# A change to a kernel

A Trainium2 kernel in raw Bass for eight cores. Each change is traced through the code before it is run; then its result is given, and at the end why.

## The inputs

From the reference program:

~~~python
kernel_name = 'mk_seq_preln_d1_jaxref_1024_3f6bd9'
def setup_inputs(seed: int = 0):
    np.random.seed(seed)
    _w = jnp.asarray
    def _L0_attn_setup():
        import jax, jax.numpy as jnp
        import numpy as np
        import math
        DK = 1024
        key = jax.random.key(seed)
        k1, k2 = jax.random.split(key)
        x = jax.random.normal(k1, (4, 2048, 1024), dtype=jnp.float32)
        W = jax.random.normal(k2, (1024, 3 * DK), dtype=jnp.float32) * (1.0 / math.sqrt(1024))
        b = jnp.zeros((3 * DK,), dtype=jnp.float32)
        return {'x': x, 'W': W, 'b': b}
    _L0_attn_in = _L0_attn_setup()
    def _L0_ffn_setup():
        import jax, jax.numpy as jnp
        import numpy as np
        D = 1024
        F = 1024
        E = 8
        K = 2
        B, T = (2, 2048)
        def _moe_forward(x, router_w, w1, w2, shared_gate_up, shared_down, shared_gate_w):
            b, t, d = x.shape
            xf = x.reshape(-1, d)
            n = xf.shape[0]
            logits = xf @ router_w
            probs = jax.nn.softmax(logits, axis=-1)
            topw, topi = jax.lax.top_k(probs, K)
            combine = jnp.zeros((n, E), dtype=probs.dtype).at[jnp.arange(n)[:, None], topi].add(topw)
            h = jax.nn.silu(jnp.einsum('nd,edf->nef', xf, w1))
            ye = jnp.einsum('nef,efd->ned', h, w2)
            routed = jnp.einsum('ne,ned->nd', combine, ye)
            gu = xf @ shared_gate_up
            gate, up = (gu[:, :F], gu[:, F:])
            shared = jax.nn.silu(gate) * up @ shared_down
            shared = jax.nn.sigmoid(xf @ shared_gate_w) * shared
            return (routed + shared).reshape(b, t, d)
        key = jax.random.key(seed)
        ks = jax.random.split(key, 7)
        std = 0.02
        x = jax.random.normal(ks[0], (B, T, D), dtype=jnp.float32)
        router_w = jax.random.normal(ks[1], (D, E), dtype=jnp.float32) * std
        w1 = jax.random.normal(ks[2], (E, D, F), dtype=jnp.float32) * std
        w2 = jax.random.normal(ks[3], (E, F, D), dtype=jnp.float32) * std
        shared_gate_up = jax.random.normal(ks[4], (D, 2 * F), dtype=jnp.float32) * std
        shared_down = jax.random.normal(ks[5], (F, D), dtype=jnp.float32) * std
        shared_gate_w = jax.random.normal(ks[6], (D, 1), dtype=jnp.float32) * std
        return {'x': x, 'router_w': router_w, 'w1': w1, 'w2': w2, 'shared_gate_up': shared_gate_up, 'shared_down': shared_down, 'shared_gate_w': shared_gate_w}
    _L0_ffn_in = _L0_ffn_setup()
    _d = {
        "L0_attn_x": _L0_attn_in["x"],
        "L0_attn_W": _L0_attn_in["W"],
        "L0_attn_b": _L0_attn_in["b"],
        "L0_ffn_router_w": _L0_ffn_in["router_w"],
        "L0_ffn_w1": _L0_ffn_in["w1"],
        "L0_ffn_w2": _L0_ffn_in["w2"],
        "L0_ffn_shared_gate_up": _L0_ffn_in["shared_gate_up"],
        "L0_ffn_shared_down": _L0_ffn_in["shared_down"],
        "L0_ffn_shared_gate_w": _L0_ffn_in["shared_gate_w"],
    }
    _x0 = _d["L0_attn_x"]
    _d["L0_attn_x"] = jax.random.normal(jax.random.fold_in(jax.random.key(seed), 1), (2, 8192, 1024), dtype=_x0.dtype)
    del _x0
    return _d
~~~

## The kernel

This version passes the check below. Parts that the changes do not touch are left out, as marked.

~~~python
import numpy as np
import concourse.bass as bass
import concourse.mybir as mybir
from concourse.bass_utils import run_bass_kernel_spmd
F32 = mybir.dt.float32
BF16 = mybir.dt.bfloat16
U32 = mybir.dt.uint32
AF = mybir.ActivationFunctionType
ALU = mybir.AluOpType
AX = mybir.AxisListType
D = 1024
NT = 16
NKB = 8
SEQ = 8192
NEG_BIG = -9.0e15
EPS = 1e-5
# ... lines 17 to 22 stand in the diff
TILE_OF = [(s % STREAMS) * (NS // STREAMS) + s // STREAMS for s in range(NS)]
UNITS = [(kb, t) for kb in range(NKB) for t in range(2 * kb, NT)]
NU = len(UNITS)
FIRST = {kb: UNITS.index((kb, 2 * kb)) for kb in range(NKB)}
LAST = {kb: UNITS.index((kb, NT - 1)) for kb in range(NKB)}
PROJECT_AT = {1: 1, 3: 2, 4: 3, 5: 4, 7: 5, 8: 6, 9: 7}
FILLERS = {73: [(0, 0)], 74: [(0, 1), (0, 2)], 75: [(1, 0)], 76: [(1, 1)], 77: [(1, 2)], 78: [(2, 0), (2, 1)], 79: [(2, 2)]}
def halves(x):
    kb, t = UNITS[x]
# ... lines 32 to 36 left out
    def wait_ge(self, sem, value):
        if value > self.seen.get(id(sem), 0):
            self.seen[id(sem)] = value
            self.e.wait_ge(sem, value)
class Job:
    def __init__(self, name, row, key, xn, xt):
        self.name, self.row, self.key, self.xn, self.xt = name, row, key, xn, xt
        self.next = None
        self.load_no = self.stats_no = self.norm_no = self.turn_no = None
def build_program():
# ... lines 47 to 70 left out
    O = [at(f"O{t}", 1024, F32, 4096 * t) for t in range(NT)]
    QT = at("QT", 8 * 2048, BF16, 65536)
    XT = [at("XT0", 8192, BF16, 98304), at("XT1", 8192, BF16, 131072)]
    XN = [at("XN0", 8192, BF16, 114688), at("XN1", 8192, BF16, 147456)]
    M = at("M", 8192, BF16, 163840)
    WV = at("WV", 8192, BF16, 163840)
    xr = at("xr", 1024, F32, 188416)
    P = [at(f"P{i}", 1024, BF16, 192512 + 2048 * i) for i in range(NP)]
    PT = [at(f"PT{i}", 1024, BF16, 200704 + 2048 * i) for i in range(3)]
    mask = at("mask", 512, BF16, 206848)
    bvr = at("bvr", 512, BF16, 207872)
    sel = [at(f"sel{i}", 128, BF16, 208896 + 256 * i) for i in range(2)]
    small_at = [209408]
# ... lines 84 to 89 stand in the diff
    def small(name, cols, dty=F32):
        nbytes = (cols * (2 if dty == BF16 else 4) + 31) // 32 * 32
        t = at(name, cols, dty, small_at[0])
        small_at[0] += nbytes
        return t
    WQT = at("WQT", 8192, BF16, 0)
    WKT = at("WKT", 8192, BF16, 16384)
    bvs = at("bvs", 512, F32, 204800)
    HB = at("HB", 8 * 2048, BF16, 98304)
# ... lines 99 to 109 left out
    WGU.append(WGU[3])
    SG = [at(f"SG{i}", 512, BF16, 204800 + 1024 * i) for i in range(2)]
    eps = small("eps", 1)
    ones = small("ones", 128, BF16)
    bqk_sb = small("bqk_sb", 16)
    bqk_bf = small("bqk_bf", 16, BF16)
    bb = small("bb", 8)
    bb_bf = small("bb_bf", 8, BF16)
    u_sb = small("u_sb", 8)
# ... lines 119 to 128 stand in the diff
    lb = small("lb", 4)
    ebias = small("ebias", 4)
    corr = small("corr", 4)
    lsum = small("lsum", 4)
    invl = small("invl", 2)
    rwg = small("rwg", 72, BF16)
    const = small("const", 145)
    iota8, io16, lt8 = const[:, 0:8], const[:, 8:24], const[:, 24:88]
    tile_of, pcol, trash, tokid = const[:, 88:127], const[:, 127:128], const[:, 128:129], const[:, 129:145]
# ... lines 138 to 167 left out
    po = [psum("po0"), psum("po1")]
    bank = [sp[0][:, 0:512], sp[0][:, 512:1024], sp[1][:, 0:512], sp[1][:, 512:1024],
            po[0][:, 0:512], po[0][:, 512:1024], po[1][:, 0:512], po[1][:, 512:1024]]
    ring = bank[4:8]
    ring_bf = [v.bitcast(BF16) for v in ring]
    S = nc.alloc_semaphore
    def many(name, k):
        return [S(f"{name}{i}") for i in range(k)]
    d_bqk, d_mask, d_const, d_rw, d_bv = S("d_bqk"), S("d_mask"), S("d_const"), S("d_rw"), S("d_bv")
# ... lines 177 to 183 stand in the diff
    d_cast = S("d_cast")
    d_rows = many("d_rows", 3)
    d_xg = many("d_xg", 3)
    d_sum = many("d_sum", 3)
    s_m, s_uw = S("s_m"), S("s_uw")
    s_pj, s_sq, s_qk, s_av = S("s_pj"), S("s_sqm"), S("s_qk"), S("s_av")
    s_wv, s_lg, s_gu, s_dp = S("s_wv"), S("s_lg"), S("s_gu"), S("s_dp")
    s_rk, s_tx, s_g1, s_th, s_g2 = S("s_rk"), S("s_tx"), S("s_g1"), S("s_th"), S("s_g2")
    s_tn, s_pt, s_at, s_xf = S("s_tn"), S("s_pt"), S("s_at"), S("s_xf")
    v_const, v_sel, v_bv, v_bqk = S("v_const"), S("v_sel"), S("v_bv"), S("v_bqk")
    v_m, v_uw, v_st, v_mv, v_nb = S("v_m"), S("v_uw"), S("v_st"), S("v_mv"), S("v_nb")
    v_qt, v_sq, v_mk, v_mx, v_nm, v_o = S("v_qt"), S("v_sq"), S("v_mk"), S("v_mx"), S("v_nm"), S("v_o")
# ... lines 196 to 202 stand in the diff
    xn_at = lambda z, j: XN[z][:, j * 1024:(j + 1) * 1024]
    xt_at = lambda z, j: XT[z][:].rearrange("p (h d n) -> p h d n", h=2, d=8)[:, j // 4, :,
                                                                             (j % 4) * 128:(j % 4) * 128 + 128]
    xo_at = lambda t: XT[1][:, (t // 2 % 4) * 2048:(t // 2 % 4) * 2048 + 2048].rearrange(
        "p (d n) -> p d n", d=8)[:, :, (t % 2) * 128:(t % 2) * 128 + 128]
    qt_cols = lambda t: QT[:].rearrange("p (d n) -> p d n", d=8)[:, :, t * 128:t * 128 + 128]
    kv, own = {}, {}
    for j in range(8):
        kv[0, j] = Job(("kv", 0, j), j * 128, ("O", 8 + j), xn_at(0, j), xt_at(0, j))
    own_keys = [("x", 0), ("x", 1)] + [("O", t) for t in range(8, 16)] + [("x", 0), ("x", 1), ("O", 15), ("O", 14)]
    for t in range(2, 16):
        own[t] = Job(("own", t), (t // 2) * 1024 + (t % 2) * 512, own_keys[t - 2], xn_at(1, (t - 2) % 8), xo_at(t))
# ... lines 215 to 235 stand in the diff
            if i < len(jobs):
                out_.append(("stats", jobs[i]))
            if 0 <= i - 1 < len(jobs):
                out_.append(("norm", jobs[i - 1]))
            if 0 <= i - 2 < len(jobs):
                out_.append(("turn", jobs[i - 2]))
        return out_
    START = in_steps([kv[0, j] for j in range(4)])
    MORE = in_steps([kv[0, j] for j in range(4, 8)] + [own[2], own[3]])
    RETIRE = {}
    for t in range(NT):
        x0 = 15 + t if t < 2 else UNITS.index((t // 2, t)) + 3
# ... lines 248 to 250 left out
        RETIRE.setdefault(x0 + 3, []).append(("xf", t))
        RETIRE.setdefault(x0 + 4, []).append(("c", t))
        RETIRE.setdefault(x0 + 5, []).append(("d", t))
    NX = max(RETIRE) + 1
    for x in RETIRE:
        RETIRE[x].sort(key=lambda v: ("d", "c", "xf", "b", "at", "a").index(v[0]))
    NORMS = {x: [] for x in range(NX)}
    first_steps = in_steps([own[t] for t in range(4, NT)])
    last_steps = in_steps([kv[1, j] for j in range(8)])
    for x in range(NU):
        kb = UNITS[x][0]
        if kb == 0:
            n = -(-len(first_steps) // max(1, 8 - x)) if first_steps else 0
            NORMS[x] += first_steps[:n]
            first_steps = first_steps[n:]
            if x >= 8:
                n = -(-len(last_steps) // max(1, 15 - x))
                NORMS[x] += last_steps[:n]
                last_steps = last_steps[n:]
        elif kb < NKB - 1:
            f, l = FIRST[kb], LAST[kb]
            if x == f + 1:
                steps = in_steps([kv[kb + 1, j] for j in range(8)])
            if x > f:
                end = l if l - f <= 3 else l - 1
# ... lines 276 to 281 stand in the diff
    loads = {}
    retire_stats, retire_norm, p_no, ring_no = {}, {}, {}, {}
    def count_steps(steps):
        for what, jb in steps:
            if what == "stats":
                jb.stats_no = counts["stats"]
                counts["stats"] += 1
            elif what == "norm":
                jb.norm_no = counts["norm"]
                counts["norm"] += 1
    def count_turn(jb):
        jb.turn_no = counts["turn"]
        counts["turn"] += 1
        ring_no["tn", jb.name] = len(ring_no)
    def count_project(p):
        for d2 in range(8):
            ring_no["pj", p, d2] = len(ring_no)
        ring_no["sq", p] = len(ring_no)
    count_steps(START)
    count_steps(MORE)
    for what, jb in START:
        if what == "turn":
            count_turn(jb)
    for what, jb in MORE:
        if what == "turn":
            count_turn(jb)
            if jb is kv[0, 4]:
# ... lines 309 to 314 stand in the diff
            ring_no["pt", x - 1] = len(ring_no)
        if 0 <= x - 2 < NU:
            for h in range(2):
                ring_no["av", x - 2, h] = len(ring_no)
        if x < NU:
            p_no["soft", x] = len(p_no)
        for what, t in RETIRE.get(x, []):
            if what == "a":
                p_no["a", t] = len(p_no)
            elif what == "b":
                for h in range(2):
                    ring_no["wv", t, h] = len(ring_no)
                retire_stats[t], retire_norm[t] = counts["stats"], counts["norm"]
                counts["stats"] += 1
                counts["norm"] += 1
            else:
# ... lines 331 to 339 stand in the diff
        jb.load_no = loads[jb.key] = loads.get(jb.key, 0) + 1
    norm_of_stats = {jb.stats_no: jb.norm_no for jb in [*kv.values(), *own.values()]}
    norm_of_stats |= {retire_stats[t]: retire_norm[t] for t in range(NT)}
    p_users = list(p_no)
    ring_users = list(ring_no)
    def normed(jb):
# ... lines 346 to 351 stand in the diff
        return s_av, 2 * LAST[kb] + 2
    def projected(p):
        return s_sq, p + 1
    def pt_done(x):
        return v_pt, x + 1
    def at_done(t):
        return a_at, t + 1
    def xf_done(t):
        return v_xf, t + 1
# ... lines 361 to 365 left out
    def ring_emptied(n):
# ... lines 367 to 372 left out
        if kind in ("av", "wv"):
            return {"av": v_o, "wv": v_r}[kind], 2 * i + ring_users[n][2] + 1
        if kind == "tn":
            return turned((kv if i[0] == "kv" else own)[i[1:] if i[0] == "kv" else i[1]])
        if kind in ("lg", "rk"):
            return v_rt, RT * i + {"lg": 1, "rk": 16}[kind]
        return {"sq": v_sq, "pt": v_pt, "at": a_at, "xf": v_xf}[kind], i + 1
# ... lines 380 to 385 left out
    def co(x):
        return x - FIRST[1] + 1
    def previous(x):
        kb, t = UNITS[x]
        return UNITS.index((kb - 1, t))
    last_of_tile = [UNITS.index((t // 2, t)) for t in range(NT)]
    def sync_program(e):
        w = Once(e)
        def load(jb):
            e.dma_start(out=stage[jb.key][:], in_=xkv[jb.row:jb.row + 128, :]).then_inc(d_stage[jb.key], 16)
        def load_next(jb):
            if jb.next is not None:
                w.wait_ge(*normed(jb))
                load(jb.next)
        def load_xr(t):
            row = (t // 2) * 1024 + (t % 2) * 512
            if t > 0:
                w.wait_ge(v_r, 2 * t)
            e.dma_start(out=xr[:], in_=xkv[row:row + 128, :]).then_inc(d_xr, 16)
        e.dma_start(out=bqk_sb[:], in_=bqk).then_inc(d_bqk, 16)
        for j in range(4):
            load(kv[0, j])
# ... lines 408 to 411 left out
        for j in range(4, 8):
            load(kv[0, j])
        load(own[2])
        load(own[3])
        w.wait_ge(v_const, 3)
        for i in range(4):
            e.dma_start(out=bvs[32 * i:32 * i + 1, :], in_=bvh[:, (i % 2) * 512:(i % 2) * 512 + 512]).then_inc(d_bv, 16)
        w.wait_ge(v_const, 5)
        e.dma_start(out=xs_rows.rearrange("(e r) c -> e r c", e=8)[:, 0, :], in_=XF[0][0:8, :]).then_inc(d_bv, 16)
        for what, jb in START + MORE:
            if what == "norm":
                load_next(jb)
        for x in range(NX):
            if PROJECT_AT.get(x) == 7:
                load_xr(0)
# ... lines 427 to 442 stand in the diff
        e.wait_ge(d_out, 16 * NT)
    def pool_program(e):
        w = Once(e)
        def load_gu(fc):
            e.dma_start(out=WGU[fc][:], in_=wguh[fc]).then_inc(d_gu[fc if fc < 7 else 3], 16)
        last_row = e.to_reg(1023)
        def cast_piece(n):
            ex, c = n // 8, n % 8
            src, dst = (w1p, wb1) if c < 4 else (w2p, wb2)
            c = c % 4 * 2048
            e.dma_start(out=dst[ex * 128:ex * 128 + 128, c:c + 2048], in_=src[ex][:, c:c + 2048]).then_inc(d_cast, 16)
        def scatter_rows(t):
            w.wait_ge(v_rt, RT * (t + 1))
            w.wait_ge(a_xn, retire_norm[t] + 1)
# ... lines 457 to 487 left out
        for x in range(NX):
            if PROJECT_AT.get(x) == 7:
                w.wait_ge(*projected(7))
                e.dma_start(out=WV[:], in_=wvh).then_inc(d_wv, 16)
            if x - 2 == LAST[6]:
# ... lines 493 to 495 left out
            for what, t in RETIRE.get(x, []):
                if what == "d":
# ... lines 498 to 504 left out
        w.wait_ge(*normed(kv[7, 6]))
        w.wait_ge(*normed(kv[7, 7]))
        w.wait_ge(v_r, 2 * NT)
        for n in range(len(p_users) - NP, len(p_users)):
            w.wait_ge(*p_read(n))
        e.dma_start(out=DW[:], in_=dwh).then_inc(d_dw, 16)
# ... lines 511 to 530 left out
        w.wait_ge(d_out, 16 * NT)
# ... lines 532 to 541 left out
        for s in range(NS - 3, NS):
            e.wait_ge(d_sum[s % 3], 16 * (s // 3 + 1))
    def vector_program(e):
        w = Once(e)
        def stats(buf, n, sem, value):
            z = n % 4
            w.wait_ge(sem, value)
            w.wait_ge(*stats_free(n))
            e.bn_stats(out=st[z][:, 0:6], in_=buf[:, 0:512])
# ... lines 551 to 567 stand in the diff
                i = ring_no["pj", p, d2] % 4
                w.wait_ge(s_pj, 8 * p + d2 + 1)
                e.tensor_scalar(out=QT[:, d2 * 2048 + p * 256:d2 * 2048 + p * 256 + 256], in0=ring[i][:, 0:256],
                                scalar1=u_sb[:, d2:d2 + 1], scalar2=None, op0=ALU.add).then_inc(v_qt, 1)
            w.wait_ge(s_sq, p + 1)
            w.wait_ge(v_uw, 3)
            e.tensor_scalar(out=s_q[:, 2 * p:2 * p + 2], in0=ring[ring_no["sq", p] % 4][:, 0:2], scalar1=b0[:], scalar2=None,
                            op0=ALU.add).then_inc(v_sq, 1)
        def softmax(x):
            kb, t = UNITS[x]
# ... lines 578 to 598 left out
        def turned_p(x):
# ... lines 600 to 605 left out
            e.tensor_copy(PT[x % 3][:, 0:n], ring_bf[ring_no["pt", x] % 4][:, 0:n]).then_inc(v_pt, 1)
        def turned_xf(t):
            w.wait_ge(s_xf, t + 1)
            w.wait_ge(s_wv, 2 * t + 2)
            e.tensor_copy(qt_cols(t), ring_bf[ring_no["xf", t] % 4].rearrange("p (d n) -> p d n", d=8)).then_inc(v_xf, 1)
        def av(x):
            kb, t = UNITS[x]
            z = x % 4
            for h in range(2):
                i = ring_no["av", x, h] % 4
                w.wait_ge(s_av, 2 * x + h + 1)
                dst = O[t][:, h * 512:h * 512 + 512]
                if kb == 0:
                    w.wait_ge(s_uw, 3)
                    if t >= 8:
                        users = [jb for jb in [*kv.values(), *own.values()] if jb.key == ("O", t)]
                        for jb in users:
                            w.wait_ge(*normed(jb))
                    e.tensor_copy(dst, ring[i]).then_inc(v_o, 1)
                else:
                    w.wait_ge(a_co, co(x))
                    w.wait_ge(v_o, 2 * previous(x) + h + 1)
                    e.scalar_tensor_tensor(out=dst, in0=dst, scalar=corr[:, z:z + 1], in1=ring[i],
                                           op0=ALU.mult, op1=ALU.add).then_inc(v_o, 1)
# ... lines 630 to 632 left out
                w.wait_ge(a_ab, t - 1)
            e.reciprocal(invl[:, t % 2:t % 2 + 1], den[:, t:t + 1]).then_inc(v_iv, 1)
        def retire_b(t):
            for h in range(2):
                i = ring_no["wv", t, h] % 4
                dst = O[t][:, h * 512:h * 512 + 512]
                w.wait_ge(s_wv, 2 * t + h + 1)
                w.wait_ge(d_xr, 16 * (t + 1))
                w.wait_ge(a_ab, t + 1)
# ... lines 642 to 648 stand in the diff
            row = XF[t % 3][:].bitcast(F32)
            w.wait_ge(s_lg, t + 1)
            if t > 1:
                w.wait_ge(v_rt, RT * (t - 1))
            e.tensor_copy(lg[i][:], ring[ring_no["lg", t] % 4][:, 0:9]).then_inc(v_rt, 1)
            w.wait_ge(v_rt, k + 1)
            e.max(m8[i][:], lg[i][:, 0:8]).then_inc(v_rt, 1)
            w.wait_ge(v_rt, k + 2)
            e.tensor_scalar(out=rsm[i][:, 0:1], in0=m8[i][:, 0:1], scalar1=-1.0, scalar2=None,
                            op0=ALU.mult).then_inc(v_rt, 1)
# ... lines 659 to 676 left out
            e.tensor_scalar(out=row[:, 513:515], in0=e3[i][:, 0:2], scalar1=rsm[i][:, 2:3], scalar2=None,
                            op0=ALU.mult).then_inc(v_rt, 1)
# ... lines 679 to 685 left out
        def retire_d(t):
# ... lines 687 to 691 left out
            counted = ring[ring_no["rk", t] % 4]
# ... lines 693 to 695 left out
            e.tensor_tensor(out=picked[i][:].rearrange("p (k e) -> p k e", k=2),
                            in0=oh[i][:].rearrange("p (k e) -> p k e", k=2),
                            in1=pos[i][:].unsqueeze(1).to_broadcast([128, 2, 8]), op=ALU.mult).then_inc(v_rt, 1)
# ... lines 699 to 701 left out
            e.scalar_tensor_tensor(out=places[:, 2 * t:2 * t + 2], in0=ixf[i][:], scalar=float(PLACES), in1=rank[i][:],
                                   op0=ALU.mult, op1=ALU.add).then_inc(v_rt, 1)
        def tables():
# ... lines 705 to 718 left out
            e.tensor_tensor(out=b1_[:, 0:64].rearrange("p (e k) -> p e k", e=8),
                            in0=n_tiles[:].unsqueeze(1).to_broadcast([128, 8, 8]),
                            in1=lt8.rearrange("p (e k) -> p e k", e=8), op=ALU.mult).then_inc(v_tab, 1)
# ... lines 722 to 733 left out
            e.tensor_scalar(out=widx[:, 0:3], in0=es[:, 0:3], scalar1=128.0, scalar2=pcol, op0=ALU.mult,
                            op1=ALU.add).then_inc(v_tab, 1)
            e.tensor_scalar(out=tmp2[:, 3:NS], in0=es[:, 3:NS], scalar1=128.0, scalar2=pcol, op0=ALU.mult,
                            op1=ALU.add).then_inc(v_tab, 1)
            w.wait_ge(v_tab, 11)
            e.scalar_tensor_tensor(out=widx[:, 3:NS], in0=same[:, 3:NS], scalar=65536.0, in1=tmp2[:, 3:NS],
                                   op0=ALU.mult, op1=ALU.add).then_inc(v_tab, 1)
            e.tensor_tensor(out=se(b0_), in0=by_e(iota8), in1=by_s(es[:]), op=ALU.is_equal).then_inc(v_tab, 1)
            w.wait_ge(v_tab, 13)
            e.tensor_tensor(out=se(b1_), in0=se(b0_), in1=by_e(tile0[:]), op=ALU.mult).then_inc(v_tab, 1)
# ... lines 744 to 746 left out
            e.tensor_tensor(out=se(b1_), in0=se(b0_), in1=by_e(run[:]), op=ALU.mult).then_inc(v_tab, 1)
# ... lines 748 to 750 left out
            e.tensor_scalar(out=row_of[:], in0=of_tile[:], scalar1=128.0, scalar2=pcol, op0=ALU.mult,
# ... lines 752 to 759 left out
            e.scalar_tensor_tensor(out=xidx[:], in0=es[:], scalar=float(PLACES), in1=row_of[:], op0=ALU.mult,
                                   op1=ALU.add).then_inc(v_tab, 1)
        def row_facts(s):
            g = XG[s % 3][:].bitcast(F32)
            w.wait_ge(d_xg[s % 3], 16 * (s // 3 + 1))
            e.scalar_tensor_tensor(out=tmp2[:, 2 * s:2 * s + 1], in0=g[:, 515:516], scalar=es[:, s:s + 1], in1=g[:, 513:514],
                                   op0=ALU.is_equal, op1=ALU.mult)
            e.scalar_tensor_tensor(out=tmp2[:, 2 * s + 1:2 * s + 2], in0=g[:, 512:513], scalar=trash, in1=valid[:, s:s + 1],
                                   op0=ALU.subtract, op1=ALU.mult).then_inc(v_rf, 1)
# ... lines 769 to 782 left out
        def gate_up(fc, g):
# ... lines 784 to 789 left out
            e.tensor_tensor(out=HB[:, fc * 2048 + g * 512:fc * 2048 + g * 512 + 512], in0=SG[n % 2][:],
                            in1=sp[n % 2][:, 512:1024], op=ALU.mult).then_inc(v_hb, 1)
# ... lines 792 to 804 left out
        e.tensor_tensor(out=bb[:], in0=bqk_sb[:, 0:8], in1=bqk_sb[:, 8:16], op=ALU.mult).then_inc(v_bqk, 1)
        w.wait_ge(v_bqk, 2)
        e.tensor_copy(bb_bf[:], bb[:]).then_inc(v_bqk, 1)
        norm_steps(START)
        for b in range(0, 8, 2):
            w.wait_ge(s_m, b + 1)
            e.tensor_scalar(out=M[:, b * 1024:b * 1024 + 512], in0=bank[b], scalar1=1.0 / 32.0, scalar2=None,
                            op0=ALU.mult).then_inc(v_m, 1)
        for b in range(0, 8, 2):
            w.wait_ge(s_m, 8 + b + 1)
            e.tensor_scalar(out=M[:, b * 1024 + 512:b * 1024 + 1024], in0=bank[b % 4], scalar1=1.0 / 32.0, scalar2=None,
                            op0=ALU.mult).then_inc(v_m, 1)
# ... lines 817 to 821 left out
        e.tensor_scalar(out=u_sb[:], in0=bank[0][:, 0:8], scalar1=1.0 / 32.0, scalar2=None, op0=ALU.mult).then_inc(v_uw, 1)
        e.tensor_scalar(out=w_bf[:], in0=bank[1][:, 0:8], scalar1=1.0 / 32.0, scalar2=None, op0=ALU.mult).then_inc(v_uw, 1)
        w.wait_ge(s_uw, 3)
        e.tensor_scalar(out=b0[:], in0=bank[2][:, 0:1], scalar1=1.0 / 32.0, scalar2=None, op0=ALU.mult).then_inc(v_uw, 1)
        norm_steps(MORE[:6])
        project(0)
        norm_steps(MORE[6:])
        for x in range(NX):
            if x < NU:
# ... lines 831 to 833 left out
            if 0 <= x - 1 < NU:
                turned_p(x - 1)
            if 0 <= x - 2 < NU:
                av(x - 2)
            for what, t in RETIRE.get(x, []):
                if what != "at":
                    {"a": retire_a, "b": retire_b, "xf": turned_xf, "c": retire_c, "d": retire_d}[what](t)
            for fc, g in FILLERS.get(x, []):
                gate_up(fc, g)
            norm_steps(NORMS[x])
        tables()
        for n in range(sum(map(len, FILLERS.values())), 32):
            gate_up(*gu_order[n])
# ... lines 847 to 852 stand in the diff
                for s in range(2):
                    row_facts(s)
                    turned_x(s)
        for s in range(NS):
            if s + 2 < NS:
                row_facts(s + 2)
            turned_h(s)
            if s + 2 < NS:
                turned_x(s + 2)
    def scalar_program(e):
        w = Once(e)
        def norm(buf, dst, n, no, sem, value):
            z = n % 4
            w.wait_ge(v_mv, n + 1)
            w.wait_ge(v_const, 1)
# ... lines 868 to 876 stand in the diff
                    continue
                kind, b = jb.name[0], jb.name[1]
                gone = (v_const, 1)
                if kind == "own" and b >= 10:
                    gone = (s_tn, own[b - 8].turn_no + 1)
                elif kind == "kv" and b == 1:
                    gone = (s_tn, own[jb.name[2] + (10 if jb.name[2] < 6 else 2)].turn_no + 1)
# ... lines 884 to 893 stand in the diff
                    w.wait_ge(*projected(b // 2 - 4))
                if kind == "kv" and b == 1:
                    w.wait_ge(*projected(7))
                if kind == "kv" and b > 1:
                    w.wait_ge(*block_done(b - 2))
                    if jb.name[2] >= 4:
                        w.wait_ge(*normed(kv[b, 2]))
                        w.wait_ge(*normed(kv[b, 3]))
                e.activation(out=jb.xt, in_=ring_bf[ring_no["tn", jb.name] % 4].rearrange("p (d n) -> p d n", d=8),
                             func=AF.Identity).then_inc(a_tn, 1)
        def turned_at(t):
            w.wait_ge(s_at, t + 1)
            w.wait_ge(s_qk, last_of_tile[t] + 1)
            e.activation(out=qt_cols(t), in_=ring_bf[ring_no["at", t] % 4].rearrange("p (d n) -> p d n", d=8),
                         func=AF.Identity).then_inc(a_at, 1)
        def project(p):
            w.wait_ge(v_uw, 1)
            for d2 in range(1, 8, 2):
                i = ring_no["pj", p, d2] % 4
                w.wait_ge(s_pj, 8 * p + d2 + 1)
                e.activation(out=QT[:, d2 * 2048 + p * 256:d2 * 2048 + p * 256 + 256], in_=ring[i][:, 0:256],
                             func=AF.Identity, bias=u_sb[:, d2:d2 + 1]).then_inc(a_qt, 1)
        def softmax(x):
            kb, t = UNITS[x]
# ... lines 918 to 922 left out
            e.activation(out=ebias[:, z:z + 1], in_=new, func=AF.Identity, bias=s_q[:, t:t + 1]).then_inc(a_eb, 1)
# ... lines 924 to 927 left out
            e.activation(out=P[p_no["soft", x] % NP][:, 0:n], in_=sp[j][:, 0:n], func=AF.Exp, bias=ebias[:, z:z + 1],
                         accum_out=lsum[:, z:z + 1]).then_inc(a_ex, 1)
            if kb > 0:
                w.wait_ge(v_o, 2 * (x - 4) + 2)
                e.activation(out=corr[:, z:z + 1], in_=old, func=AF.Exp, scale=-1.0, bias=new).then_inc(a_co, 1)
# ... lines 933 to 935 left out
                e.activation(out=den[:, t:t + 1], in_=den[:, t:t + 1], func=AF.Identity, scale=corr[:, z:z + 1],
                             bias=lsum[:, z:z + 1]).then_inc(a_dn, 1)
            else:
                w.wait_ge(a_ex, x + 1)
                e.activation(out=den[:, t:t + 1], in_=lsum[:, z:z + 1], func=AF.Identity).then_inc(a_dn, 1)
        def retire_a(t):
# ... lines 942 to 944 left out
            e.activation(out=P[p_no["a", t] % NP][:], in_=O[t][:], func=AF.Identity,
                         scale=invl[:, t % 2:t % 2 + 1]).then_inc(a_ab, 1)
        def retire_b(t):
            norm(O[t], xf_rows[t % 3], retire_stats[t], retire_norm[t], *rows_scattered(t))
        def retire_c(t):
            i = t % 2
            w.wait_ge(v_rt, RT * t + 3)
            e.activation(out=pe8[i][:], in_=lg[i][:, 0:8], func=AF.Exp, bias=rsm[i][:, 0:1], accum_out=rsm[i][:, 1:2])
            e.activation(out=e3[i][:, 0:2], in_=m8[i][:, 0:2], func=AF.Exp, bias=rsm[i][:, 0:1])
            e.activation(out=e3[i][:, 2:3], in_=lg[i][:, 8:9], func=AF.Exp, scale=-1.0).then_inc(a_rt, 1)
        def gate(fc, g):
            n = gu_no[fc, g]
            w.wait_ge(s_gu, 2 * n + 1)
            if n >= 2:
                w.wait_ge(v_hb, n - 1)
            w.wait_ge(s_av, 2 * NU)
            w.wait_ge(*pt_done(NU - 1))
            e.activation(out=SG[n % 2][:], in_=sp[n % 2][:, 0:512], func=AF.Silu).then_inc(a_sg, 1)
        norm_steps(START)
        for b in range(1, 8, 2):
# ... lines 965 to 980 stand in the diff
                project(PROJECT_AT[x])
            for what, t in RETIRE.get(x, []):
                if what in ("a", "at", "b", "c"):
                    {"a": retire_a, "at": turned_at, "b": retire_b, "c": retire_c}[what](t)
# ... lines 985 to 991 stand in the diff
        for s in range(NS + 1):
            if s < NS:
                for h in range(2):
                    w.wait_ge(s_g1, 2 * s + h + 1)
                    if s >= 2:
                        w.wait_ge(s_th, s - 1)
                    e.activation(out=HS[s % 2][:, h * 512:h * 512 + 512], in_=bank[h], func=AF.Silu).then_inc(a_h, 1)
            if s >= 1:
# ... lines 1000 to 1003 left out
                e.activation(out=YB[(s - 1) % 3][:], in_=po[(s - 1) % 2][:], func=AF.Identity,
                             scale=coef[:, s - 1:s]).then_inc(a_y, 1)
    def tensor_program(e):
        w = Once(e)
        def project(p):
            if p == 0:
                jobs = [kv[0, 0], kv[0, 4]]
# ... lines 1011 to 1013 left out
            else:
                jobs = [own[2 * p], own[2 * p + 1]]
# ... lines 1016 to 1020 left out
            w.wait_ge(*turned(jobs[0]))
            w.wait_ge(*turned(jobs[1]))
            for d2 in range(8):
                n = ring_no["pj", p, d2]
# ... lines 1025 to 1029 left out
            n = ring_no["sq", p]
            w.wait_ge(*ring_emptied(n - 4))
            w.wait_ge(v_uw, 2)
            for a in range(2):
                for d in range(8):
                    mm = e.matmul(ring[n % 4][:, a:a + 1], lhs(d, a), w_bf[:, d:d + 1], start=(d == 0), stop=(d == 7))
            mm.then_inc(s_sq, 1)
        def turn(n, rows, k, done):
            w.wait_ge(d_const, 32)
            w.wait_ge(*ring_emptied(n - 4))
# ... lines 1040 to 1050 stand in the diff
        def turn_at(t):
            w.wait_ge(a_ab, t + 1)
            turn(ring_no["at", t], P[p_no["a", t] % NP], 8, s_at)
        def turn_xf(t):
            w.wait_ge(a_xn, retire_norm[t] + 1)
            turn(ring_no["xf", t], xf_rows[t % 3], 8, s_xf)
        def qk(x):
            kb, t = UNITS[x]
            j = x % 2
            if x == 0:
                w.wait_ge(v_uw, 3)
            elif x == 1:
# ... lines 1063 to 1067 left out
            for h in range(halves(x)):
                for i in range(4):
                    w.wait_ge(*turned(kv[kb, h * 4 + i]))
# ... lines 1071 to 1074 left out
        def av(x):
            kb, t = UNITS[x]
            nch = 4 * halves(x)
            w.wait_ge(*pt_done(x))
            for i in range(nch):
                w.wait_ge(*normed(kv[kb, i]))
            for h in range(2):
                n = ring_no["av", x, h]
# ... lines 1083 to 1088 left out
        def retire_b(t):
            w.wait_ge(*at_done(t))
            w.wait_ge(d_wv, 16)
            w.wait_ge(v_bv, 2)
            w.wait_ge(v_sel, 6)
            for h in range(2):
                n = ring_no["wv", t, h]
# ... lines 1096 to 1100 left out
        def retire_c(t):
            w.wait_ge(*xf_done(t))
            w.wait_ge(d_rw, 16)
            n = ring_no["lg", t]
# ... lines 1105 to 1109 left out
        def retire_d(t):
            w.wait_ge(v_rt, RT * t + 7)
            w.wait_ge(d_const, 32)
            n = ring_no["rk", t]
# ... lines 1114 to 1155 left out
        def gate_up(fc, g):
            n = gu_no[fc, g]
            w.wait_ge(d_gu[fc if fc < 7 else 3], 32 if fc == 7 else 16)
            if n < 2:
                w.wait_ge(a_ex, NU - 1 + n)
# ... lines 1161 to 1173 left out
                mm = e.matmul(bank[b], WQT[:, c * 1024 + b * 128:c * 1024 + b * 128 + 128],
                              WKT[:, c * 1024:c * 1024 + 512], start=(c == 0), stop=(c == 7))
                if c == 7:
                    mm.then_inc(s_m, 1)
        for b in range(8):
            w.wait_ge(a_m if b % 2 else v_m, b // 2 + 1 if b < 4 else b // 2 + 3)
            for c in range(8):
                w.wait_ge(d_wk[c], 16)
                mm = e.matmul(bank[b % 4], WQT[:, c * 1024 + b * 128:c * 1024 + b * 128 + 128],
# ... lines 1183 to 1189 stand in the diff
        w.wait_ge(v_const, 2)
        for o, W_, s0 in ((0, WKT, 0), (1, WQT, 8)):
            for d in range(8):
                for c in range(8):
                    mm = e.matmul(bank[o][:, d:d + 1], W_[:, c * 1024 + d * 128:c * 1024 + d * 128 + 128],
                                  bqk_bf[:, s0 + c:s0 + c + 1], start=(c == 0), stop=(c == 7))
            mm.then_inc(s_uw, 1)
# ... lines 1197 to 1208 stand in the diff
                turn_p(x - 1)
            if 0 <= x - 2 < NU:
                av(x - 2)
            for what, t in RETIRE.get(x, []):
                if what != "a":
# ... lines 1214 to 1220 stand in the diff
            w.wait_ge(*ring_emptied(n))
        w.wait_ge(d_dw, 16)
        for t in range(NT):
            j = t % 2
            if t >= 2:
                w.wait_ge(v_y, t - 1)
            for fc in range(8):
                w.wait_ge(v_hb, gu_no[fc, t // 4] + 1)
            for fc in range(8):
# ... lines 1230 to 1265 left out
def _mask_for(c):
# ... lines 1267 to 1269 left out
    for n, s in enumerate(_tiles(c)):
        if s == c:
            m[:, n * 128:(n + 1) * 128] = np.where(j <= i, 0.0, NEG_BIG)
        elif s > c:
# ... lines 1274 to 1317 left out
~~~

## The check

Each version is built for the chip and then run in the instruction-level simulator with its race detector on. The run must end, and the outputs must be finite and agree with the reference within bounds. A version can fail by a data race, a semaphore race, a deadlock, NaN or inf, wrong values, a read of memory that it has not written, or a refusal by the build. The simulator fills memory that was never written with NaN and refuses most reads of bytes that still belong to an earlier tile.

## Change 1, to the kernel above

~~~diff
--- before.py
+++ after.py
@@ -17,6 +17,7 @@
 NP = 4
 NS = 39
 TX_AT = 11
+SPILL = 6
 CASTS = 52
 STREAMS = 3
 PLACES = 2048
@@ -84,6 +85,8 @@
     stage = {("x", i): at(f"xs{i}", 1024, F32, 180224 + 4096 * i) for i in range(2)}
     for t in range(8, 16):
         stage["O", t] = O[t]
+    for t in range(SPILL):
+        stage["S", t] = O[t]
     for z in range(2):
         for i in range(2):
             stage["Y%d" % z, i] = at(f"Y{z}{i}", 1024, F32, (98304, 131072)[z] + 8192 + 4096 * i)
@@ -119,10 +122,11 @@
     w_bf = small("w_bf", 8, BF16)
     b0 = small("b0", 1)
     st = [small(f"st{i}", 12) for i in range(4)]
-    mvr = [small(f"mvr{i}", 5) for i in range(4)]
+    mvr = [small(f"mvr{i}", 6) for i in range(4)]
     mv = [v[:, 0:2] for v in mvr]
     rs = [v[:, 2:4] for v in mvr]
     nb = [v[:, 4:5] for v in mvr]
+    shift = [v[:, 5:6] for v in mvr]
     s_q = small("s_q", NT)
     nm = small("nm", NT * 2)
     den = small("den", NT)
@@ -177,7 +181,7 @@
     d_w = many("d_wqk", 8)
     d_wk = many("d_wkh", 8)
     d_stage = {key: S("st_%s%d" % key) for key in stage}
-    d_xr, d_wv, d_dw, d_out = S("d_xr"), S("d_wv"), S("d_dw"), S("d_out")
+    d_xr, d_wv, d_dw, d_out, d_spill, d_back = S("d_xr"), S("d_wv"), S("d_dw"), S("d_out"), S("d_spill"), S("d_back")
     d_gu = many("d_gu", 7)
     d_w1 = many("d_w1", STREAMS)
     d_w2 = many("d_w2", STREAMS)
@@ -196,7 +200,7 @@
     v_iv, v_r, v_rt, v_hb, v_y = S("v_iv"), S("v_r"), S("v_rt"), S("v_hb"), S("v_y")
     v_pt, v_xf = S("v_pt"), S("v_xf")
     v_tab, v_tx, v_th, v_rf, v_cf = S("v_tab"), S("v_tx"), S("v_th"), S("v_rf"), S("v_cf")
-    a_tn, a_at = S("a_tn"), S("a_at")
+    a_tn, a_at, a_sh = S("a_tn"), S("a_at"), S("a_sh")
     a_m, a_qt, a_ln, a_rs, a_xn = S("a_m"), S("a_qt"), S("a_ln"), S("a_rs"), S("a_xn")
     a_eb, a_ex, a_co, a_dn = S("a_eb"), S("a_ex"), S("a_co"), S("a_dn")
     a_ab, a_rt, a_sg, a_h, a_y = S("a_ab"), S("a_rt"), S("a_sg"), S("a_h"), S("a_y")
@@ -215,21 +219,31 @@
     keys1 = [("x", 0), ("x", 1), ("O", 15), ("O", 14), ("x", 0), ("x", 1), ("x", 0), ("x", 1)]
     for kb in range(1, NKB):
         z = kb % 2
-        keys = [("x", 0), ("x", 1), ("Y%d" % z, 0), ("Y%d" % z, 1), ("x", 0), ("x", 1), ("x", 0), ("x", 1)]
+        keys = keys1
+        if kb > 1:
+            keys = [("x", 0), ("x", 1), ("Y%d" % z, 0), ("Y%d" % z, 1), ("x", 0), ("x", 1), ("x", 0), ("x", 1)]
+        if kb > 2:
+            keys[4:8] = [("S", i) for i in range(4)]
+        if kb > 3:
+            keys[2:4] = [("S", 4), ("S", 5)]
         for j in range(8):
-            kv[kb, j] = Job(("kv", kb, j), kb * 1024 + j * 128, (keys1 if kb == 1 else keys)[j], xn_at(z, j), xt_at(z, j))
+            kv[kb, j] = Job(("kv", kb, j), kb * 1024 + j * 128, keys[j], xn_at(z, j), xt_at(z, j))
     for chain in ([own[2], own[12], kv[1, 0], kv[1, 4], kv[1, 6]], [own[3], own[13], kv[1, 1], kv[1, 5], kv[1, 7]],
                   [kv[0, 7], own[11], own[14], kv[1, 2]], [kv[0, 6], own[10], own[15], kv[1, 3]],
                   *[[kv[0, j], own[j + 4]] for j in range(6)]):
         for p, q in zip(chain, chain[1:]):
             p.next = q
-    for kb in range(1, NKB - 1):
-        for i in range(2):
-            kv[kb, 6 + i].next = kv[kb + 1, i]
-    for kb in range(2, NKB):
-        for i in range(2):
-            kv[kb, i].next = kv[kb, 4 + i]
-            kv[kb, 4 + i].next = kv[kb, 6 + i]
+    for i in range(2):
+        kv[1, 6 + i].next = kv[2, i]
+        kv[2, i].next = kv[2, 4 + i]
+        kv[2, 4 + i].next = kv[2, 6 + i]
+        kv[2, 6 + i].next = kv[3, i]
+        kv[3, i].next = kv[4, i]
+    for i in range(4):
+        kv[3, 4 + i].next = kv[4, 4 + i]
+    for kb in range(4, NKB - 1):
+        for j in range(8):
+            kv[kb, j].next = kv[kb + 1, j]
     def in_steps(jobs):
         out_ = []
         for i in range(len(jobs) + 2):
@@ -276,6 +290,12 @@
                 n = -(-len(steps) // max(1, end + 1 - x))
                 NORMS[x] += steps[:n]
                 steps = steps[n:]
+    def turns_of(steps):
+        return [jb for what, jb in steps if what == "turn"]
+    def turns_early(x):
+        return turns_of(NORMS[x - 1]) if 0 < x and x - 1 not in LAST.values() else []
+    def turns_late(x):
+        return turns_of(NORMS[x]) if x in LAST.values() else []
     RT = 19
     TAB = 23
     counts = {"stats": 0, "norm": 0, "turn": 0}
@@ -309,6 +329,8 @@
                 count_project(0)
     gu_order = []
     for x in range(NX):
+        for jb in turns_early(x):
+            count_turn(jb)
         if x in PROJECT_AT:
             count_project(PROJECT_AT[x])
         if 0 <= x - 1 < NU:
@@ -331,9 +353,8 @@
                 ring_no[{"c": "lg", "d": "rk"}.get(what, what), t] = len(ring_no)
         gu_order += FILLERS.get(x, [])
         count_steps(NORMS[x])
-        for what, jb in NORMS[x]:
-            if what == "turn":
-                count_turn(jb)
+        for jb in turns_late(x):
+            count_turn(jb)
     gu_order += [(fc, g) for fc in range(8) for g in range(4) if (fc, g) not in gu_order]
     gu_no = {v: n for n, v in enumerate(gu_order)}
     for jb in sorted([*kv.values(), *own.values()], key=lambda jb: jb.stats_no):
@@ -346,6 +367,8 @@
         return a_xn, jb.norm_no + 1
     def turned(jb):
         return a_tn, jb.turn_no + 1
+    def spilled(t):
+        return d_spill, 16 * (t + 1)
     def stats_free(n):
         return a_xn, norm_of_stats[n - 4] + 1 if n >= 4 else 0
     def block_done(kb):
@@ -427,16 +450,31 @@
             for what, t in RETIRE.get(x, []):
                 if what == "b" and t + 1 < NT:
                     load_xr(t + 1)
-            if x < NU and 1 <= UNITS[x][0] < NKB - 1 and x == FIRST[UNITS[x][0]] + 1:
-                kb = UNITS[x][0]
-                for i in (2, 3):
-                    if kb >= 3:
-                        w.wait_ge(*normed(kv[kb - 1, i]))
+                elif what == "xf" and t < SPILL:
+                    w.wait_ge(v_r, 2 * t + 2)
+                    e.dma_start(out=out[t * 128:(t + 1) * 128, :], in_=O[t][:]).then_inc(d_spill, 16)
+            for kb in (1, 2):
+                if x == FIRST[kb] + 1:
                     w.wait_ge(*block_done(kb - 1))
-                    load(kv[kb + 1, i])
+                    for i in (2, 3):
+                        load(kv[kb + 1, i])
+            if x == FIRST[2]:
+                for i in range(4):
+                    w.wait_ge(*spilled(i))
+                    w.wait_ge(a_xn, retire_norm[i] + 1)
+                    load(kv[3, 4 + i])
+            if x == FIRST[3]:
+                for i in range(2):
+                    w.wait_ge(*spilled(4 + i))
+                    w.wait_ge(a_xn, retire_norm[4 + i] + 1)
+                    load(kv[4, 2 + i])
             for what, jb in NORMS[x]:
                 if what == "norm":
                     load_next(jb)
+        for t in range(SPILL):
+            w.wait_ge(*spilled(t))
+            w.wait_ge(*normed(kv[7, t + 4 if t < 4 else t - 2]))
+            e.dma_start(out=O[t][:], in_=out[t * 128:(t + 1) * 128, :]).then_inc(d_back, 16)
         for t in range(NT):
             w.wait_ge(v_y, t + 1)
             e.dma_start(out=out[t * 128:(t + 1) * 128, :], in_=O[t][:]).then_inc(d_out, 16)
@@ -551,17 +589,12 @@
             e.bn_stats(out=st[z][:, 6:12], in_=buf[:, 512:1024]).then_inc(v_st, 1)
             w.wait_ge(v_st, n + 1)
             e.bn_aggr(out=mv[z], in_=st[z][:]).then_inc(v_mv, 1)
-        def minus_mean(n, no):
-            z = n % 4
-            w.wait_ge(a_rs, no + 1)
-            e.tensor_scalar(out=nb[z], in0=mv[z][:, 0:1], scalar1=rs[z][:, 1:2], scalar2=-1.0,
-                            op0=ALU.mult, op1=ALU.mult).then_inc(v_nb, 1)
+            w.wait_ge(v_mv, n + 1)
+            e.tensor_scalar(out=nb[z], in0=mv[z][:, 0:1], scalar1=-1.0, scalar2=None, op0=ALU.mult).then_inc(v_nb, 1)
         def norm_steps(steps):
             for what, jb in steps:
                 if what == "stats":
                     stats(stage[jb.key], jb.stats_no, d_stage[jb.key], 16 * jb.load_no)
-                elif what == "norm":
-                    minus_mean(jb.stats_no, jb.norm_no)
         def project(p):
             w.wait_ge(v_uw, 1)
             for d2 in range(0, 8, 2):
@@ -642,7 +675,6 @@
                 e.tensor_tensor(out=dst, in0=ring[i], in1=xr[:, h * 512:h * 512 + 512], op=ALU.add).then_inc(v_r, 1)
             n = retire_stats[t]
             stats(O[t], n, v_r, 2 * t + 2)
-            minus_mean(n, retire_norm[t])
         def retire_c(t):
             i = t % 2
             k = RT * t
@@ -847,6 +879,8 @@
         for t in range(NT):
             w.wait_ge(s_dp, t + 1)
             w.wait_ge(v_rt, RT * t + 11)
+            if t < SPILL:
+                w.wait_ge(d_back, 16 * SPILL)
             e.scalar_tensor_tensor(out=O[t][:], in0=po[t % 2][:], scalar=g_sb[:, t:t + 1], in1=O[t][:],
                                    op0=ALU.mult, op1=ALU.add).then_inc(v_y, 1)
             if t == TX_AT:
@@ -868,9 +902,12 @@
             e.activation(out=rs[z][:, 0:1], in_=mv[z][:, 1:2], func=AF.Ln, bias=eps[:]).then_inc(a_ln, 1)
             w.wait_ge(a_ln, no + 1)
             e.activation(out=rs[z][:, 1:2], in_=rs[z][:, 0:1], func=AF.Exp, scale=-0.5).then_inc(a_rs, 1)
-            w.wait_ge(v_nb, no + 1)
+            w.wait_ge(v_nb, n + 1)
+            w.wait_ge(a_rs, no + 1)
+            e.activation(out=shift[z], in_=nb[z], func=AF.Identity, scale=rs[z][:, 1:2]).then_inc(a_sh, 1)
+            w.wait_ge(a_sh, no + 1)
             w.wait_ge(sem, value)
-            e.activation(out=dst, in_=buf[:], func=AF.Identity, scale=rs[z][:, 1:2], bias=nb[z]).then_inc(a_xn, 1)
+            e.activation(out=dst, in_=buf[:], func=AF.Identity, scale=rs[z][:, 1:2], bias=shift[z]).then_inc(a_xn, 1)
         def norm_steps(steps):
             for what, jb in steps:
                 if what != "norm":
@@ -884,10 +921,8 @@
                 elif kind == "kv" and b > 1:
                     gone = block_done(b - 2)
                 norm(stage[jb.key], jb.xn, jb.stats_no, jb.norm_no, *gone)
-        def turned_rows(steps):
-            for what, jb in steps:
-                if what != "turn":
-                    continue
+        def turned_rows(jobs):
+            for jb in jobs:
                 kind, b = jb.name[0], jb.name[1]
                 w.wait_ge(s_tn, jb.turn_no + 1)
                 if kind == "own" and b // 2 > 4:
@@ -965,16 +1000,17 @@
             w.wait_ge(s_m, b + 1)
             e.activation(out=M[:, b * 1024:b * 1024 + 512], in_=bank[b], func=AF.Identity, scale=1.0 / 32.0).then_inc(a_m, 1)
         for b in range(1, 8, 2):
-            turned_rows(START[b // 2 * 3:b // 2 * 3 + 3])
+            turned_rows(turns_of(START[b // 2 * 3:b // 2 * 3 + 3]))
             w.wait_ge(s_m, 8 + b + 1)
             e.activation(out=M[:, b * 1024 + 512:b * 1024 + 1024], in_=bank[b % 4], func=AF.Identity,
                          scale=1.0 / 32.0).then_inc(a_m, 1)
         norm_steps(MORE[:6])
-        turned_rows(MORE[:6])
+        turned_rows(turns_of(MORE[:6]))
         project(0)
         norm_steps(MORE[6:])
-        turned_rows(MORE[6:])
+        turned_rows(turns_of(MORE[6:]))
         for x in range(NX):
+            turned_rows(turns_early(x))
             if x < NU:
                 softmax(x)
             if x in PROJECT_AT:
@@ -985,7 +1021,7 @@
             for fc, g in FILLERS.get(x, []):
                 gate(fc, g)
             norm_steps(NORMS[x])
-            turned_rows(NORMS[x])
+            turned_rows(turns_late(x))
         for n in range(sum(map(len, FILLERS.values())), 32):
             gate(*gu_order[n])
         w.wait_ge(s_dp, NT)
@@ -1040,11 +1076,10 @@
             for c in range(k):
                 mm = e.transpose(ring_bf[n % 4][:, c * 128:c * 128 + 128], rows[:, c * 128:c * 128 + 128], ident)
             mm.then_inc(done, 1)
-        def turn_rows(steps):
-            for what, jb in steps:
-                if what == "turn":
-                    w.wait_ge(*normed(jb))
-                    turn(ring_no["tn", jb.name], jb.xn, 8, s_tn)
+        def turn_rows(jobs):
+            for jb in jobs:
+                w.wait_ge(*normed(jb))
+                turn(ring_no["tn", jb.name], jb.xn, 8, s_tn)
         def turn_p(x):
             w.wait_ge(a_ex, x + 1)
             turn(ring_no["pt", x], P[p_no["soft", x] % NP], 4 * halves(x), s_pt)
@@ -1183,7 +1218,7 @@
                               WKT[:, c * 1024 + 512:c * 1024 + 1024], start=(c == 0), stop=(c == 7))
             mm.then_inc(s_m, 1)
             if b % 2:
-                turn_rows(START[b // 2 * 3:b // 2 * 3 + 3])
+                turn_rows(turns_of(START[b // 2 * 3:b // 2 * 3 + 3]))
         w.wait_ge(v_m, 8)
         w.wait_ge(a_m, 7)
         w.wait_ge(v_bqk, 3)
@@ -1197,12 +1232,13 @@
         for c in range(8):
             mm = e.matmul(bank[2][:, 0:1], ones[:], bb_bf[:, c:c + 1], start=(c == 0), stop=(c == 7))
         mm.then_inc(s_uw, 1)
-        turn_rows(MORE[:6])
+        turn_rows(turns_of(MORE[:6]))
         project(0)
-        turn_rows(MORE[6:])
+        turn_rows(turns_of(MORE[6:]))
         for x in range(NX):
             if x < NU:
                 qk(x)
+            turn_rows(turns_early(x))
             if x in PROJECT_AT:
                 project(PROJECT_AT[x])
             if 0 <= x - 1 < NU:
@@ -1214,7 +1250,7 @@
                     {"at": turn_at, "b": retire_b, "xf": turn_xf, "c": retire_c, "d": retire_d}[what](t)
             for fc, g in FILLERS.get(x, []):
                 gate_up(fc, g)
-            turn_rows(NORMS[x])
+            turn_rows(turns_late(x))
         for n in range(sum(map(len, FILLERS.values())), 32):
             gate_up(*gu_order[n])
         for n in range(len(ring_users) - 4, len(ring_users)):
~~~

### Trace

1. The diff in order.
- `SPILL = 6`; stage keys ("S", t) alias `O[0..5]`, each with its own semaphore through `d_stage`.
- `mvr` grows from 5 to 6 columns; `shift` is column 5.
- New semaphores: `d_spill`, `d_back`, `a_sh`.
- Key lists and `next` chains for kv blocks 2 to 7 change.
- `turns_early`/`turns_late` move the transposes, and the ring numbering follows them.
- Sync: spills of O[t] to `out`, loads into O[0..5], loads back at the end.
- Vector: `minus_mean` becomes a negated mean inside `stats`; the final add waits `d_back`.
- Scalar: `shift = nb*rs` is computed by an activation; `turned_rows` takes jobs.
- Tensor: `turn_rows` takes jobs and is called early.

2. Space. `small` rounds to 32 bytes: 5 fp32 take 20 bytes and 6 take 24, both padded to 32. There is no growth. Semaphores grow by 3 plus 6 stage semaphores. The printed names come to under the 256 on the core, of which some are reserved.

3. Norm chain. Vector `stats(n)`: `bn_aggr` increments v_mv, then a wait on v_mv n+1, then `nb[z] = -mean`, v_nb n+1. Stats are numbered in vector order, so v_nb now counts by n, and Scalar waits `v_nb, n + 1`. Slot reuse z = n%4: stats(n) waits `stats_free(n)`, a_xn of the norm of n-4, which follows the shift of n-4. Since that activation itself waits `a_sh, no+1`, both nb and shift are free by then. `a_sh` is raised once per norm, in scalar order, numbered `no`, as a_rs is. The retire norms also pass through `norm`. Shift = rs*(-mean), the same value as before. The old `minus_mean` waited a_rs on Vector; dropping it only removes a coupling.

4. Retirement and O[t]. Does a spilled O[t] still get used? `LAST` use: tile t has units kb = 0..t//2. t=0,1 end at kb 0; t=2,3 at kb 1; t=4,5 at kb 2. After retire_b, O[t] holds the residual; norm(O[t]) writes xf_rows. The row for the final add is read much later, and `d_back` covers it. The spill waits `v_r, 2t+2`, both halves of O[t] written. Is a later read of O[t] present in retire_a, at an earlier step? The activation in retire_a reads O[t] before retire_b's write, so it is ordered.

5. Loads over O[t]. For kb 3: at `x == FIRST[2]`, the loads wait `spilled(i)` and `a_xn, retire_norm[i]+1`. The norm reads O[i] and increments a_xn; bn_stats reads precede it through v_mv. All readers are covered.
d_spill is shared: `spilled(t)` waits 16(t+1). Step 2's DMA rule matters: two spills in flight on one semaphore let a wait of 16(t+1) be met by increments of a later spill. Which spills overlap?

6. Units: FIRST: kb0 has 16 units (0..15), kb1 14 (16..29), kb2 12 (30..41), kb3 10 (42..51), kb4 8 (52..59), kb5 6, kb6 4, kb7 2, NU=72. RETIRE: x0 for t=0 is 15, t=1 16; t=2: UNITS.index((1,2))+3 = 19; t=3: 20; t=4: index((2,4)) = 30, +3 = 33; t=5: 34. "xf" is at x0+3: x = 18, 19, 22, 23, 36, 37. Spills go out in order t=0..5 on the Sync queue, without a wait between two of them except `v_r, 2t+2`. Spill 1 is issued at x=19 after v_r 4, with no wait for spill 0 to land.
The first wait on d_spill is at x=30, `spilled(0)` = 16, after spills 0..3 are issued. All four share d_spill, so value 16 may be reached with parts of 0 and parts of 1. The Trainium skill's DMA page states exactly this: two DMAs in flight that share a semaphore can satisfy a wait for the first before it has landed, because engines finish independently.

7. Is each spill ordered by something else before the next? Between spill 0 (x=18) and spill 1 (x=19) Sync passes waits on v_r, `load_xr`, and the kb 1 block: at `x == FIRST[1]+1` = 17, before spill 0. Between them `load_next` waits a_xn. None waits d_spill. d_stage semaphores differ. So nothing orders spill 0's completion before spill 1's increments.
The wait `d_spill >= 16`, with up to 64 issued, can be met by other increments unless Sync has learned by then that these spills landed. That would fit a semaphore race: a wait that different increments can meet.

8. Does the kernel's passing code already share a semaphore among DMAs in flight? `d_out` is waited only at `16*NT`, the total. `d_cast` has its waits in omitted lines. `d_stage` is per buffer and loads on one are serialised by normed. `d_xr`: load_xr(t) waits `v_r, 2t`, which follows `d_xr 16t`, so it is serialised. `d_gu[3]` is waited at 32 for fc 7 and at 16 for fc 3; its second load's ordering is in an omitted line. `d_bv` is issued 4+ times in flight; its waits are unprinted. `d_xg`, `d_sum`, `d_rows` come in threes. The printed intermediate waits thus keep one DMA in flight per semaphore, and `d_spill` does not.

9. First trip by number: at x=30 Sync waits 16, then a_xn, then loads kv[3,4] into O[0]; then 32, 48, 64 for the rest. `Once` records each. At x=42 the waits are `spilled(4)` = 80 and `spilled(5)` = 96; spills 4 and 5 are issued at x=36 and 37, both possibly in flight, though 0..3 are complete by the wait of 64. A wait of 80 can again be met by a mix. Whether the load of `O[0]` might overwrite bytes spill 0 still reads is left open here; an ambiguous wait would be flagged at the semaphore first.

10. Remaining places. Loading back: waits spilled(t) at 16..96, already seen at the maximum and skipped; `normed(kv[7, ...])`: t=0..3 map to j=4..7, t=4,5 to j=2,3, matching the keys. The six `d_back` DMAs share one semaphore, but Vector waits only 96, the total.
The load back reads `out` rows after all spills, and the final store of the same rows waits v_y, after d_back 96.
Load numbering: `load_no` counts per key in stats order; S 0: kv 3..7 j=4, and next chains follow the same order. kv[3,2], kv[3,3] use Y1, loaded at FIRST[2]+1 after block_done(1). kv[4,2], kv[4,3] use S 4, 5.
Key ("x", i): kv[3,i].next = kv[4,i], and onward; x is fed by kv[2,6+i] to kv[3,i].

11. Early turns. Tensor order at x: qk, turns_early, project, turn_p, av, retire; ring numbering counts early turns first, then project, pt, av, matching. Scalar runs turned_rows before softmax. A turn for NORMS[x-1] waits normed, done on Scalar at x-1. qk(x) precedes turns on Tensor, and needs `turned(kv[kb,...])`; steps ending at l-1 have their turns at l, while those at l are turned late. Ring_emptied(n-4) for early turns points at earlier ring users such as av(x-3), emptied by Vector or Scalar at an earlier step. No cycle shows.

12. Forecast. Deadlock and numerics close on the printed lines. The standing fault is likely `d_spill`: spills with no wait on it between them, against waits at 16, 32 and 48, and again at 80. A race detector that looks for waits met by different increments should report it regardless of simulated timing, at the first `spilled(0)` wait or at the second unsynchronised increment. A data race on O[0] is the weaker reading of the same place.

Verdict before the run: it fails with a semaphore race (chance of passing: 14 in 100).

### Result

The version failed with a semaphore race.

~~~text
SemaphoreRace: SP (I-312) waits for semaphore $145 d_spill >= 80, which can be met by SP (I-302) (incremented it to 80) and also by SP (I-305) (incremented it to 96): on hardware the wait may pass after either.
~~~

## Trying a fix

Step 9 found this wait: SP's `d_spill >= 80` is `spilled(4)` at `x == FIRST[3]`; I-302 is the spill of O[4], I-305 that of O[5], issued without a completion wait between them. Each tile's spill gets its own semaphore, which mends it; the waits of steps 6 and 7 then count one spill each.

~~~diff
--- before.py
+++ after.py
@@ -182,5 +182,6 @@
     d_wk = many("d_wkh", 8)
     d_stage = {key: S("st_%s%d" % key) for key in stage}
-    d_xr, d_wv, d_dw, d_out, d_spill, d_back = S("d_xr"), S("d_wv"), S("d_dw"), S("d_out"), S("d_spill"), S("d_back")
+    d_xr, d_wv, d_dw, d_out, d_back = S("d_xr"), S("d_wv"), S("d_dw"), S("d_out"), S("d_back")
+    d_spill = many("d_spill", SPILL)
     d_gu = many("d_gu", 7)
     d_w1 = many("d_w1", STREAMS)
@@ -369,5 +370,5 @@
         return a_tn, jb.turn_no + 1
     def spilled(t):
-        return d_spill, 16 * (t + 1)
+        return d_spill[t], 16
     def stats_free(n):
         return a_xn, norm_of_stats[n - 4] + 1 if n >= 4 else 0
@@ -453,5 +454,5 @@
                 elif what == "xf" and t < SPILL:
                     w.wait_ge(v_r, 2 * t + 2)
-                    e.dma_start(out=out[t * 128:(t + 1) * 128, :], in_=O[t][:]).then_inc(d_spill, 16)
+                    e.dma_start(out=out[t * 128:(t + 1) * 128, :], in_=O[t][:]).then_inc(d_spill[t], 16)
             for kb in (1, 2):
                 if x == FIRST[kb] + 1:
~~~

Each `d_spill[t]` gains 16 once, so no other spill can meet its wait, and both the loads over O[t] and the loads back follow that wait. `d_back` is awaited only at its total of 96. Five more semaphores are needed; the printed names and $145 suggest room. The remaining risk is a second fault in the new staging chains or early turns, partly behind left-out lines. Chance of passing: 80 in 100.

The patched version passed the check.

The run confirms that with `d_spill[t]` no other spill can meet a tile's wait, and that no second fault shows in the simulator; the patched version was not run on a chip. The patch cures the fault, adds no wait and costs five semaphores. That they fit is shown by the build. No run tested the staging chains or early turns alone.

## Why change 1 failed

The rule, from the DMA page and the message: two DMAs in flight on one semaphore let a wait for the first pass before it has landed. Before the change these lines had no spill to wait for, and each staging buffer had its own load semaphore. The waits of 16, 32 and 48 have the same form in the code, but the run passed them; the message does not say why.

On a chip a pass on mixed increments does not prove that the spill has finished reading `O[4]` when `load(kv[4, 2])` writes it. One ring orders a later write after an earlier read; nothing orders engines, but here the spill and the load cover the same 128 partitions on one queue, so each partition rides the same engine in both. Whether wrong bytes would reach `out` was not run.

The trace in hindsight. Steps 6 and 7 decided it, and step 9 counted the reported pair.

Step 12 is off on the place: "at the first `spilled(0)` wait or at the second unsynchronised increment". The reported wait is the one of `spilled(4)`.

Step 8's "The printed intermediate waits thus keep one DMA in flight per semaphore" rested partly on left-out lines for `d_bv`, `d_cast` and `d_gu[3]`. Step 2 left the total of semaphores open; the patched version allocates five more than the failing one and was built.

Three smaller slips stand in the trace. Step 6 says that the spills go out "without a wait between two of them except `v_r, 2t+2`"; step 7 lists other waits, and between the spills of `O[3]` and `O[4]` Sync waits for `spilled(0)` to `spilled(3)`. Step 1 says that key lists and `next` chains change for "kv blocks 2 to 7", but block 2 keeps its keys and its chain; the changes begin with block 3. Step 5 cites "Step 2's DMA rule", which is the DMA page's rule, stated in step 6.

The patched version settles the doubts on the norm chain, early turns and load-back as far as the simulator goes. Step 9's possible overwrite of `O[0]` is ruled out there, because the load waits for `d_spill[0]`.

To carry over. When a change puts several DMAs on one semaphore, list which can be in flight at each wait. An increment that a `>=` wait does not count is safe when it is ordered after the wait, or after the increments that the wait counts; a DMA that the waiting engine does not already know complete and that may land before either can make the count ambiguous.
